# Transformer layer with rotary causal attention and a top-1 expert feed-forward

A Trainium2 kernel in raw Bass, and a series of changes to it. Each change is traced through the code, then its result is given.

The kernel pipelines 16 sequences of 256 tokens through attention and an expert layer; each engine runs its own queue over steps -2 to 17, and `due` decides from slot tables which sequence a piece of work belongs to. The tensor engine transposes x, projects it, forms one set of scores for the maxima ("a") and one for the probabilities ("b"), multiplies by V, and then computes the output projection, residual, routing and experts in PSUM. Fp32 values are split into bf16, float16 or float32r parts; the parts of q and k go through the DRAM tensor `plain`, from which the sync queue loads `k_plain`, `q_diag`, `q_plain` and `k_diag`, double-buffered by parity. The scalar, vector and pool engines share the exponentials, splits, normalisations and copies. Counting semaphores order the engines and the DMAs against each other, with `after` turning a sequence index into a count, and `x_in` rotating over five slots.

## The inputs

The reference program's inputs, by name, type and shape:

~~~text
L0_attn_x: float32 [16, 256, 128]
L0_attn_wq: float32 [128, 128]
L0_attn_bq: float32 [128]
L0_attn_wk: float32 [128, 128]
L0_attn_bk: float32 [128]
L0_attn_wv: float32 [128, 128]
L0_attn_bv: float32 [128]
L0_attn_wo: float32 [128, 128]
L0_attn_bo: float32 [128]
L0_ffn_wg: float32 [128, 8]
L0_ffn_W: float32 [8, 128, 128]
L0_ffn_b: float32 [8, 128]
~~~

## The kernel

This version passes the check below. Parts that the changes do not touch are left out, as marked.

~~~python
import numpy as np
import concourse.bass as bass
from concourse import mybir
from contextlib import ExitStack
B, S, D = 16, 256, 128
H, HD = 16, 8
E = 8
TOK_TILES = S // 128
CAPACITY = B * S // E
PAIRS, PH = 8, 2
BLK = 64
NBLK = S // BLK
TERMS = 6
KEPT = 5
Q_PARTS, K_PARTS = ((0, 1, 2), (3, 4), (5,)), ((0, 3, 5), (1, 4), (2,))
SCORE_ROWS = PH * HD * TERMS
MAX_ROWS = 3 * (H // 2)
ONE_ROW = SCORE_ROWS + MAX_ROWS
EPS = 1e-5
NEG = -3.0e9
BIG = float(2.0 ** 100)
SCALE = float(1.0 / np.sqrt(np.float32(HD)))
SHIFT = 20.0
PARTS = 3
V_ROWS = PH * PARTS + PH
G_OUT = V_ROWS * HD
V_ROW = PAIRS * HD
CHUNKS = [((0,), (2 * h, 2 * h + 1)) for h in range(4)]
CHUNKS += [((2,), (0, 1, 2, 3)), ((2,), (4, 5, 6, 7)), ((3,), tuple(range(PAIRS)))]
CHUNKS += [((1,), (2 * h, 2 * h + 1)) for h in range(4)]
NCH = len(CHUNKS)
B_CHUNKS = [(0, (2 * h, 2 * h + 1)) for h in range(4)] + [(1, (g,)) for g in range(PAIRS)]
NB = len(B_CHUNKS)
N_FIRST = 4
LOWS = "DPADPDADPDAP"
SLOTS = 64
PE_AT = dict(
# ... lines 38 to 42 left out
ACT_AT = dict(
# ... lines 44 to 46 left out
DVE_AT = dict(
# ... lines 48 to 51 left out
POOL_AT = dict(
    low=(129, 135, 136, 139, 141, 143, 145, 146, 148, 149, 150, 192), norm=(195, 196), rs1=202, parts=80, vparts=76,
    seen=211, rot=2, rest=(5, 6, 9), out=334)
LAST_AT = [dict(e=(286, 287, 301, 307), sel=(287, 331), add=337), dict()]
CONSTS = {}
def _layout():
    at = 0
    for name, w in (("ident", 128), ("before", 128), ("cos", S), ("sin", S), ("mask_a", BLK), ("mask_b", BLK),
                    ("stacked", BLK), ("head_is", PH), ("tie", E), ("max_sel", H // 2)):
        CONSTS[name] = (at, w)
        at += w
    return at
NCONST = _layout()
def width(j):
    return S - BLK * j
def group_columns(chunk):
    return sum(width(j) for j in chunk[0])
def columns_of(chunk):
    return group_columns(chunk) * len(chunk[1])
def parts_of(chunk):
    blocks, groups = chunk
    return [(j, g, group_columns(chunk) * i + sum(width(b) for b in blocks[:n]))
            for i, g in enumerate(groups) for n, j in enumerate(blocks)]
def b_width(k):
    return 192 if B_CHUNKS[k][0] == 0 else 448
def b_columns(k):
    return b_width(k) * len(B_CHUNKS[k][1])
def b_parts(k):
    t, groups = B_CHUNKS[k]
    blocks = ((1, 64, 64), (0, 0, 128)) if t == 0 else ((3, 192, 64), (2, 128, 128), (1, 128, 128), (0, 128, 128))
    return [(j, g, b_width(k) * i + sum(w for _, _, w in blocks[:n]), q, w)
            for i, g in enumerate(groups) for n, (j, q, w) in enumerate(blocks)]
def pv_tiles(k):
    t, groups = B_CHUNKS[k]
    blocks = (1, 0) if t == 0 else (3, 2, 1, 0)
    return [(g, j, n == 0, 256 * i + 128 * n) for i, g in enumerate(groups) for n, j in enumerate(blocks)]
def lows_of(who, k=NB):
    return LOWS[:k].count(who)
LOW_SEM = dict(D="low_dve", P="low_pool", A="low_act")
def layer_kernel(nc, x, wq, bq, wk, bk, wv, bv, wo, bo, wg, W, b, const, expert_rows, out):
    f32, fr, bf, hf = mybir.dt.float32, mybir.dt.float32r, mybir.dt.bfloat16, mybir.dt.float16
    ALU, ACT, AX = mybir.AluOpType, mybir.ActivationFunctionType, mybir.AxisListType
# ... lines 94 to 96 left out
    plain = nc.dram_tensor("plain_parts", shape, bf, kind="Internal").ap()
    with ExitStack() as ctx:
        def sb(name, shape, dt=f32):
            return ctx.enter_context(nc.sbuf_tensor(name, shape, dt))
        def pb(name, shape):
            return ctx.enter_context(nc.psum_tensor(name, shape, f32))
        def sem(name):
            return ctx.enter_context(nc.semaphore(name))
        cst = sb("cst", [128, NCONST])
        def C(name, rows=slice(0, 128)):
            at, w = CONSTS[name]
            return cst[rows, at:at + w]
# ... lines 109 to 126 left out
        rows_in = sb("rows_in", [E, E * 128])
        b_row = sb("b_row", [1, E * 128])
        route_rows = sb("route_rows", [128, E * 128], fr)
        ident_bf = sb("ident_bf", [128, 128], bf)
        mask_a_bf, mask_b_bf = sb("mask_a_bf", [128, BLK], bf), sb("mask_b_bf", [128, BLK], bf)
        stacked_bf = sb("stacked_bf", [128, BLK], bf)
        before_bf, ones_bf = sb("before_bf", [128, 128], bf), sb("ones_bf", [128, 128], bf)
        zero = sb("zero", [128, 1])
        one, minus_half = sb("one", [1, 128]), sb("minus_half", [128, 2])
        x_in = [sb(f"x_in{i}", [128, 2, 128]) for i in range(KEPT)]
        xt_hi = [sb(f"xt_hi{p}", [128, S], fr) for p in range(2)]
        xt_lo = [sb(f"xt_lo{p}", [128, S], fr) for p in range(2)]
        rot = sb("rot", [128, 2, S])
        rot_1, rot_2, rot_3 = (sb(f"rot_{i}", [128, 2, S], bf) for i in (1, 2, 3))
        rot_rest = sb("rot_rest", [128, 2, S])
        v_parts = sb("v_parts", [128, 2, PH, PARTS, V_ROW], bf)
        v_rest = sb("v_rest", [128, 2, 128])
        q_diag = [sb(f"q_diag{p}", [128, PAIRS, NBLK, PH, BLK], bf) for p in range(2)]
        k_plain = [sb(f"k_plain{p}", [128, PAIRS, S], bf) for p in range(2)]
# ... lines 146 to 148 left out
        max_rows = sb("max_rows", [2 * MAX_ROWS, S], bf)
        v_mov = [sb(f"v_mov{p}", [128, NBLK, V_ROWS, V_ROW], bf) for p in range(2)]
        k_diag = [sb(f"k_diag{p}", [128, PAIRS, NBLK, PH, BLK], bf) for p in range(2)]
        q_plain = [sb(f"q_plain{p}", [128, PAIRS, S], bf) for p in range(2)]
        pv_rows = sb("pv_rows", [128, 2, PAIRS, G_OUT])
        inv_den = sb("inv_den", [128, 2, H])
        two_parts, all_parts = sb("two_parts", [128, H, HD]), sb("all_parts", [128, H, HD])
        attn_rows = sb("attn_rows", [128, 2, 128])
        attn = sb("attn", [128, S])
        y_last = sb("y_last", [128, 2, 128])
        z1, z2 = sb("z1", [128, 2, 128]), sb("z2", [128, 2, 128])
        x1 = [sb(f"xn{p}", [128, 2, 128]) for p in range(2)]
        minus_mean = sb("minus_mean", [128, 2])
        y_sel, y_out = sb("y_sel", [128, 2, 128]), sb("y_out", [128, 2, 128])
        st1, mv1, rs1 = sb("st1", [128, 2, 6]), sb("mv1", [128, 2, 2]), sb("rs1", [128, 2])
        st2, mv2, rs2 = sb("st2", [128, 2, 6]), sb("mv2", [128, 2, 2]), sb("rs2", [128, 2])
        x1t_hi, x1t_lo = sb("x1t_hi", [128, S], fr), sb("x1t_lo", [128, S], fr)
        logits = sb("logits", [128, 2, E])
        top, below, e_gate = sb("top", [128, 2]), sb("below", [128, 2, E]), sb("e_gate", [128, 2, E])
# ... lines 168 to 175 left out
        ps_a, ps_b = [ps_ab[:, i, :] for i in range(2)], [ps_ab[:, i, :] for i in range(2, 4)]
        ps_pv = pb("ps_pv", [128, PAIRS, G_OUT])
        ps_m = pb("ps_m", [128, 2, 512])
        ps_n = pb("ps_n", [128, 512])
        y_and_x = ps_n[:, 0:2 * 128].rearrange("p (t f) -> p t f", t=2)
        ps_log = ps_n[:, 0:4 * E].rearrange("p (t w e) -> p t w e", t=2, w=2)
        ps_loc = ps_n[:, 32:32 + 2 * E].rearrange("p (t e) -> p t e", t=2)
        ps_route = ps_n[0:E, 64:64 + S]
        names = []
        names += """w_loaded vw_loaded ident_loaded late_loaded tables_loaded x_loaded parts_written
                    aops_loaded0 aops_loaded1 bops_loaded0 bops_loaded1 maxrows_loaded v_loaded
                    one_loaded stored""".split()
        names += """start_dve start_pool start_act swapped w_split consts_done bias_ps bias_done late_dve late_pe out_parted""".split()
        names += """xt_ready xh_done xl_done qk_ready roped rot_done""".split()
        names += """rot1_done rest_done rot2_done rot3_done""".split()
        names += """a_ready a_taken widened parted ex_ready maxrows_done v_ready v1_done vrest_done v2_done v3_done""".split()
        names += """b_ready exp_done subtracted low_dve low_pool low_act pv_ready""".split()
        names += """pv_copied den_done two_done all_done normed turned attn_done y_ready st1_done mv1_done ve1_done
                    rs1_done x1_done""".split()
# ... lines 195 to 199 left out
        def after(eng, name, t, per=1, k=0):
            n = t * per + k
            if isinstance(n, int):
                n = min(n, B * per)
                if n <= 0:
                    return
            eng.wait_ge(s_[name], n)
        def words(v):
            return v.bitcast(f32)
        def parts_free(eng, a):
            after(eng, "parts_written", a, PARTS_WRITTEN)
        def of_seq(v, t):
            return v[t] if isinstance(t, int) else v[bass.ds(t, 1)].squeeze(0)
        def diag_block(t, g, j):
            return t[:, g, j, :, :].rearrange("p h r -> p (h r)")
        def diag_rows(t, hl):
            n = HD * TERMS
            return t[n * hl:n * hl + n, :, :, hl, :].rearrange("p g j r -> p (g j) r")
        def head_rows(parts, hl):
            return parts[hl].rearrange("d t g (j r) -> (d t) (g j) r", r=BLK)
        def max_part(i):
            return max_parts[:, :, 0:2 * MAX_ROWS].rearrange("p j (half t m) -> p j half t m", half=2, t=3)[:, :, :, i, :]
        def by_half(t):
            return t[:, :, :].rearrange("p j (half m) -> p j half m", half=2)
        def expert_bank(d, t):
            return ps_ab[:, 2 * t:2 * t + 2, :] if is_step(d, B - 1) else ps_m
        def x1_of(d, p):
            return x_in[(B - 1) % KEPT] if is_step(d, B - 1) else x1[p]
        def gate_of(d):
            return gate_last if is_step(d, B - 1) else gate_kept
        def fine(buf, k):
            n = len(B_CHUNKS[k][1])
            return buf[:, k, :].rearrange("p (g x) -> p g x", g=n)[:, :, BLK:]
        def b_scores(k):
            return ps_b[k % 2][:, 0:b_columns(k)].rearrange("p (g x) -> p g x", x=b_width(k))
        def kept_probs(k):
            return probs[:, lows_of("P", k) % 2, 0:b_columns(k)].rearrange("p (g x) -> p g x", x=b_width(k))
        def low_ready(eng, c, k):
            after(eng, LOW_SEM[LOWS[k]], c, lows_of(LOWS[k]), lows_of(LOWS[k], k + 1))
        def bank_free(eng, c, k):
            if LOWS[k] == "P":
                after(eng, "exp_done", c, NB, k + 1)
            else:
                low_ready(eng, c, k)
        def is_step(s, which):
            return isinstance(s, int) and s == which
        def has(t):
            return not isinstance(t, int) or 0 <= t < B
        def maxima_bank(t, k):
            return (ps_a + ps_b)[k % 4] if is_step(t, 0) else ps_a[k % 2]
        def due(table, name, s, slot, p, half):
            at = table[name]
            for k, pos in enumerate(at if isinstance(at, tuple) else (at,)):
                for lag in range(6):
                    t = s + 2 - lag
                    where = LAST_AT[t - (B - 2)].get(name) if isinstance(t, int) and B - 2 <= t < B else None
                    place = pos if where is None else where[k] if isinstance(where, tuple) else where
                    if place == SLOTS * lag + slot and has(t):
                        yield k, t, (p + lag) % 2, half(2 - lag)
        block = ctx.enter_context(nc.Block())
        def all_steps(eng, step):
            for s in range(-2, B + 2):
                step(s, s % 2, lambda o: (s + o) // 2)
        W_LOADED, VW_LOADED, LATE_LOADED = 4 * 16, 3 * 16, 5 * 16
        PARTS_WRITTEN, OPS_LOADED = 2 * TERMS * 16, (1 + PH) * 16
        @block.sync
        def _(sp):
            sp.dma_start(cst[:, 0:128], const[:, 0:128]).then_inc(s_["ident_loaded"], 16)
            sp.dma_start(x_in[0][:, :, :], of_seq(x_t, 0)).then_inc(s_["x_loaded"], 16)
            for i, wa, ba in ((0, wq, bq), (2, wk, bk)):
                sp.dma_start(w_in[:, i, :], wa).then_inc(s_["w_loaded"], 16)
                sp.dma_start(bias_rows[:, i, :], ba.rearrange("(o n) -> o n", o=1)).then_inc(s_["w_loaded"], 16)
            sp.dma_start(w_in[:, 4, :], wv).then_inc(s_["vw_loaded"], 16)
            for i, a in ((4, bv), (5, bo)):
                sp.dma_start(bias_rows[:, i, :], a.rearrange("(o n) -> o n", o=1)).then_inc(s_["vw_loaded"], 16)
            sp.dma_start(cst[:, 128:NCONST], const[:, 128:NCONST]).then_inc(s_["tables_loaded"], 16)
            w = s_["late_loaded"]
            sp.dma_start(w_exp[:, :, :], W.rearrange("e f h -> f e h")).then_inc(w, 16)
            sp.dma_start(wo_in[:, :], wo).then_inc(w, 16)
            sp.dma_start(wg_in[:, :], wg).then_inc(w, 16)
            sp.dma_start(b_row[:, :], b.rearrange("(o e) f -> o (e f)", o=1)).then_inc(w, 16)
            sp.dma_start(rows_in[:, :], expert_rows[0:E, :]).then_inc(w, 16)
            def load_q_plain(b, p):
                qp = of_seq(plain, b)[0]
                sp.dma_start(q_plain[p][0:SCORE_ROWS, :, :], qp.rearrange("h d t g x -> (h d t) g x"))\
                    .then_inc(s_[f"bops_loaded{p}"], 16)
            def load_k_diag(b, p, hl):
                kp = of_seq(plain, b)[1]
                sp.dma_start(diag_rows(k_diag[p], hl), head_rows(kp, hl)).then_inc(s_[f"bops_loaded{p}"], 16)
            def step(s, p, half):
                n, a, b, c, d, e = s + 2, s + 1, s, s - 1, s - 2, s - 3
                q = 1 - p
                b_ahead = has(b) and not (is_step(s, 0) or is_step(s, 1))
                if has(n) and not is_step(s, -2):
                    after(sp, "xt_ready", n)
                    after(sp, "y_ready", n - KEPT + 1)
                    sp.dma_start(x_in[n % KEPT][:, :, :], of_seq(x_t, n)).then_inc(s_["x_loaded"], 16)
                if b_ahead:
                    after(sp, "b_ready", b - 2, NB, NB)
                    load_q_plain(b, p)
                def write(src, part, done):
                    if has(a):
                        after(sp, done, a, 1, 1)
                        for qk, taus in ((0, Q_PARTS[part]), (1, K_PARTS[part])):
                            for tau in taus:
                                sp.dma_start(of_seq(plain, a)[qk, :, :, tau].rearrange("h d g x -> (h d) (g x)"),
                                             src[:, qk, :]).then_inc(s_["parts_written"], 16)
                if not (is_step(s, -1) or is_step(s, 0)):
                    write(rot_1, 0, "rot1_done")
                if b_ahead:
                    load_k_diag(b, p, 0)
                write(rot_2, 1, "rot2_done")
                if b_ahead:
                    load_k_diag(b, p, 1)
                write(rot_3, 2, "rot3_done")
                if has(b) and not is_step(s, 0):
                    load_v(b, p)
                if has(a):
                    after(sp, "parts_written", a, PARTS_WRITTEN, PARTS_WRITTEN)
                    qp, kp = of_seq(plain, a)[0], of_seq(plain, a)[1]
                    if is_step(s, -1) or is_step(s, 0):
                        sp.wait_ge(s_["start_pool"], 1 + 2 * a)
                    after(sp, "a_ready", a - 2, NCH, NCH)
                    sp.dma_start(k_plain[q][0:SCORE_ROWS, :, :], kp.rearrange("h d t g x -> (h d t) g x"))\
                        .then_inc(s_[f"aops_loaded{q}"], 16)
                    for hl in range(PH):
                        sp.dma_start(diag_rows(q_diag[q], hl), head_rows(qp, hl)).then_inc(s_[f"aops_loaded{q}"], 16)
                    if is_step(s, -1) or is_step(s, 0):
                        if is_step(s, -1):
                            sp.wait_ge(s_["start_act"], 1)
                        else:
                            sp.wait_ge(s_["start_pool"], 4)
                        sp.dma_start(words(q_plain[q][ONE_ROW:ONE_ROW + 1, :, :].rearrange("p g x -> p (g x)")),
                                     expert_rows[E:E + 1, :]).then_inc(s_["one_loaded"], 16)
                        load_q_plain(a, q)
                        for hl in range(PH):
                            load_k_diag(a, q, hl)
                if is_step(s, 0):
                    load_v(b, p)
            def load_v(b, p):
                if is_step(b, 0):
                    sp.wait_ge(s_["start_pool"], 5)
                after(sp, "pv_ready", b - 2, NB, NB)
                after(sp, "v3_done", b, 1, 1)
                for jj in range(2):
                    for hl in range(PH):
                        sp.dma_start(v_mov[p][BLK * hl:BLK * hl + BLK, jj:NBLK:2, PARTS * hl:PARTS * hl + PARTS, :]
                                     .rearrange("r t i x -> r t (i x)"),
                                     v_parts[BLK * jj:BLK * jj + BLK, :, hl, :, :].rearrange("r t i x -> r t (i x)"))\
                            .then_inc(s_["v_loaded"], 16)
            all_steps(sp, step)
            for t in range(2):
                sp.wait_ge(s_["last_done"], t + 1)
                sp.dma_start(of_seq(out_t, B - 1)[:, t, :], y_last[:, t, :]).then_inc(s_["last_stored"], 16)
        @block.gpsimd
        def _(pool):
            def inverse_deviation(mv, rs, n, d):
                after(pool, f"mv{n}_done", d, 2, 2)
                pool.tensor_scalar(rs[:, :], mv[:, :, 1], EPS, None, ALU.add).then_inc(s_[f"ve{n}_done"], 1)
                after(pool, f"ve{n}_done", d, 1, 1)
                pool.tensor_tensor(rs[:, :], rs[:, :], minus_half[:, :], ALU.pow).then_inc(s_[f"rs{n}_done"], 1)
            def output(e):
# ... lines 362 to 367 left out
                for t in range(2):
                    last = pool.tensor_scalar(y_out[:, t, :], z2[:, t, :], minus_mean[:, t:t + 1], rs2[:, t:t + 1],
                                              ALU.add, ALU.mult)
                last.then_inc(s_["out_done"], 1)
                after(pool, "out_done", e, 1, 1)
                pool.dma_start(of_seq(out_t, e), y_out[:, :, :]).then_inc(s_["stored"], 16)
            def normalise(d, t):
                parts = pv_rows[:, t, :, 0:PH * PARTS * HD].rearrange("p g (h i x) -> p g h i x", h=PH, i=PARTS)
# ... lines 376 to 385 left out
            def split_low(c, k):
                after(pool, "exp_done", c, NB, k + 1)
                pool.tensor_tensor(fine(low, k), kept_probs(k), fine(high, k), ALU.subtract).then_inc(s_["low_pool"], 1)
# ... lines 389 to 393 left out
            def start_late():
                pool.wait_ge(s_["w_split"], 2)
                pool.memset(words(q_diag[1][:, :, :, :, :].rearrange("p g j h r -> p (g j h r)")), 0.0)
                pool.memset(words(k_plain[1][:, :, :].rearrange("p g x -> p (g x)")), 0.0).then_inc(s_["start_pool"], 1)
                pool.memset(seen[:, :], 0.0)
                pool.memset(words(k_diag[1][:, :, :, :, :].rearrange("p g j h r -> p (g j h r)")), 0.0)
                pool.memset(words(q_plain[1][:, :, :].rearrange("p g x -> p (g x)")), 0.0).then_inc(s_["start_pool"], 1)
            def start_products():
                pool.wait_ge(s_["rot3_done"], 2)
                for v in v_mov:
                    last = pool.memset(words(v[:, :, :, :].rearrange("p j i x -> p (j i x)")), 0.0)
                last.then_inc(s_["start_pool"], 1)
                for v in (high, low):
                    pool.memset(v[:, :, 0:BLK], 0.0)
                    last = pool.memset(v[:, 0:4, 256:256 + BLK], 0.0)
                last.then_inc(s_["start_pool"], 1)
            def step(s, p, half):
                for slot in range(SLOTS):
# ... lines 412 to 481 left out
        def _(act):
            def mark_heads(p):
# ... lines 484 to 489 left out
                for g in range(PAIRS):
                    at = PH * (g % 4)
                    last = act.activation(k_diag[p][rows, g, :, :, :],
                                          C("max_sel", rows)[:, at:at + PH].unsqueeze(1).unsqueeze(3)
                                          .broadcast_to([MAX_ROWS + 1, NBLK, PH, BLK]), ACT.Copy)
                last.then_inc(s_["start_act"], 1)
            def copy_products(c, t):
                after(act, "pv_ready", c, NB, NB if t else N_FIRST)
                after(act, "normed", c, 2, t - 1)
                act.activation(pv_rows[:, t, :, :], ps_pv[:, :, :], ACT.Copy).then_inc(s_["pv_copied"], 1)
            def write_part_1(n):
                after(act, "rot1_done", n, 1, 1)
                for qk, taus in ((0, Q_PARTS[0]), (1, K_PARTS[0])):
                    for tau in taus:
                        act.dma_start(of_seq(plain, n)[qk, :, :, tau].rearrange("h d g x -> (h d) (g x)"),
                                      rot_1[:, qk, :]).then_inc(s_["parts_written"], 16)
            def narrow_tables():
                act.wait_ge(s_["tables_loaded"], 16)
                for to, name in ((ident_bf, "ident"), (mask_a_bf, "mask_a"), (mask_b_bf, "mask_b"), (stacked_bf, "stacked"),
                                 (before_bf, "before")):
                    act.activation(to[:, :], C(name), ACT.Copy)
                act.activation(minus_ident[:, :], C("ident"), ACT.Copy, scale=-1.0).then_inc(s_["consts_done"], 1)
            act.wait_ge(s_["start_dve"], 1)
            act.activation(words(k_diag[0][:, :, :, :, :].rearrange("p g j h r -> p (g j h r)")),
                           zero[:, :].broadcast_to([128, PAIRS * S]), ACT.Copy)
            act.activation(words(q_plain[0][:, :, :].rearrange("p g x -> p (g x)")),
                           zero[:, :].broadcast_to([128, PAIRS * S // 2]), ACT.Copy).then_inc(s_["start_act"], 1)
            def step(s, p, half):
                for slot in range(SLOTS):
# ... lines 519 to 527 left out
                    for k, c, _, _ in due(ACT_AT, "low", *now):
                        if LOWS[k] == "A":
                            after(act, "subtracted", c, lows_of("A"), lows_of("A", k + 1))
                            act.activation(fine(low, k), b_scores(k), ACT.Copy).then_inc(s_["low_act"], 1)
                    for t, c, _, _ in due(ACT_AT, "copy", *now):
                        copy_products(c, t)
                    for _, d, _, _ in due(ACT_AT, "attn", *now):
                        after(act, "turned", d, 1, 1)
                        act.activation(attn[:, :], ps_n[:, 0:S], ACT.Copy).then_inc(s_["attn_done"], 1)
                    for _, d, _, _ in due(ACT_AT, "x1h", *now):
                        after(act, "x1t_ready", d, 1, 1)
                        act.activation(x1t_hi[:, :], ps_n[:, 0:S], ACT.Copy).then_inc(s_["x1h_done"], 1)
                    for _, n, pn, _ in due(ACT_AT, "xh", *now):
                        after(act, "xt_ready", n, 1, 1)
                        after(act, "v_ready", n - 2, 1, 1)
                        act.activation(xt_hi[pn][:, :], ps_m[:, 1, 0:S], ACT.Copy).then_inc(s_["xh_done"], 1)
                        if is_step(n, 0):
                            narrow_tables()
                        if is_step(n, 1):
                            write_part_1(0)
                            mark_heads(0)
                    for _, b, _, _ in due(ACT_AT, "v1", *now):
                        after(act, "v_ready", b, 1, 1)
                        after(act, "v_loaded", b, 4 * 16)
                        act.activation(v_parts[:, :, :, 0, :], ps_m[:, 0, 0:256].rearrange("p (t h x) -> p t h x", t=2, h=PH),
                                       ACT.Copy).then_inc(s_["v1_done"], 1)
                    for _, b, pb_, _ in due(ACT_AT, "maxrows", *now):
                        after(act, "ex_ready", b, 1, 1)
                        after(act, "maxrows_loaded", b, 2 * 16)
                        for jj in range(2):
                            last = act.activation(max_rows[:, :].rearrange("m (i jj r) -> m jj i r", i=2, jj=2)[:, jj],
                                                  ps_n[64 * jj:64 * jj + 2 * MAX_ROWS, 0:2 * BLK]
                                                  .rearrange("m (i r) -> m i r", i=2), ACT.Copy)
                        last.then_inc(s_["maxrows_done"], 1)
                        after(act, "maxrows_done", b, 1, 1)
                        after(act, "pv_ready", b - 2, NB, NB)
                        for half_at in range(2):
                            act.dma_start(q_plain[pb_][SCORE_ROWS:SCORE_ROWS + MAX_ROWS, 4 * half_at:4 * half_at + 4, :],
                                          max_rows[MAX_ROWS * half_at:MAX_ROWS * half_at + MAX_ROWS, :].unsqueeze(1)
                                          .broadcast_to([MAX_ROWS, 4, S])).then_inc(s_["maxrows_loaded"], 16)
                    for _, n, _, _ in due(ACT_AT, "rot1", *now):
                        after(act, "rot_done", n, 1, 1)
                        parts_free(act, n)
                        act.activation(rot_1[:, :, :], rot[:, :, :], ACT.Copy).then_inc(s_["rot1_done"], 1)
                        if is_step(n, 1):
                            write_part_1(1)
                            mark_heads(1)
                    for _, d, _, _ in due(ACT_AT, "egate", *now):
                        after(act, "below_done", d, 1, 1)
                        act.activation(e_gate[:, :, :], below[:, :, :], ACT.Exp).then_inc(s_["egate_done"], 1)
                    for _, d, _, _ in due(ACT_AT, "route", *now):
                        after(act, "loc_ready", d, 1, 1)
                        after(act, "kept_done", d, 1, 1)
                        if is_step(d, 0):
                            act.wait_ge(s_["late_dve"], 8)
                        act.activation(route[0:E, :], ps_route, ACT.Copy, bias=-BIG, scale=BIG).then_inc(s_["route_done"], 1)
            all_steps(act, step)
        @block.vector
        def _(dve):
            dve.memset(zero[:, :], 0.0).then_inc(s_["start_dve"], 1)
            dve.memset(one[:, :], 1.0)
            dve.wait_ge(s_["w_loaded"], W_LOADED)
            for i in (0, 2):
                for t, rows in ((w_in, 128), (bias_rows, 1)):
                    src, dst = (t[0:rows, i + o, :].rearrange("p (m two) -> p m two", two=2) for o in (0, 1))
                    dve.tensor_scalar(dst[:, :, 0], src[:, :, 1], -1.0, None, ALU.mult)
                    last = dve.tensor_copy(dst[:, :, 1], src[:, :, 0])
            last.then_inc(s_["swapped"], 1)
            def as_drawn(v):
                return v.rearrange("p (g h d) -> p g h d", g=PAIRS, h=PH)
            def group_last(v):
                return v.rearrange("p (h d g) -> p g h d", g=PAIRS, h=PH)
            dve.wait_ge(s_["swapped"], 1)
            for i in range(4):
                last = dve.tensor_copy(group_last(bias_turned[:, i, :]), as_drawn(bias_rows[:, i, :]))
            last.then_inc(s_["swapped"], 1)
            for i in range(4):
                last = dve.tensor_copy(group_last(w_hi[:, i, :]), as_drawn(w_in[:, i, :]))
            last.then_inc(s_["w_split"], 1)
            dve.wait_ge(s_["w_split"], 1)
            for i in range(4):
                last = dve.tensor_tensor(group_last(w_lo[:, i, :]), as_drawn(w_in[:, i, :]),
                                         group_last(w_hi[:, i, :].bitcast(f32)), ALU.subtract)
            last.then_inc(s_["w_split"], 1)
            def head_first(v):
                return v.rearrange("p (h g d) -> p g h d", g=PAIRS, h=PH)
            def split_wv():
                dve.wait_ge(s_["vw_loaded"], VW_LOADED)
                as_drawn_v = w_in[:, 4, :].rearrange("p (g h d) -> p g h d", g=PAIRS, h=PH)
                dve.tensor_copy(head_first(w_hi[:, 4, :]), as_drawn_v).then_inc(s_["w_split"], 1)
                dve.wait_ge(s_["w_split"], 3)
                dve.tensor_tensor(head_first(w_lo[:, 4, :]), as_drawn_v, head_first(w_hi[:, 4, :].bitcast(f32)), ALU.subtract)\
                    .then_inc(s_["w_split"], 1)
                dve.wait_ge(s_["bias_ps"], 1)
                dve.tensor_copy(bias_cols[:, :], ps_n[:, 0:5]).then_inc(s_["bias_done"], 1)
                dve.wait_ge(s_["bias_done"], 1)
                dve.wait_ge(s_["tables_loaded"], 16)
            def split_first():
                dve.wait_ge(s_["roped"], 1)
                dve.tensor_tensor(rot[:, :, :], rot_c[:, :, :], rot_s[:, :, :], ALU.add).then_inc(s_["rot_done"], 1)
                dve.wait_ge(s_["rot1_done"], 1)
                dve.tensor_tensor(rot_rest[:, :, :], rot[:, :, :], rot_1[:, :, :], ALU.subtract).then_inc(s_["rest_done"], 1)
                dve.wait_ge(s_["rest_done"], 1)
                dve.tensor_copy(rot_2[:, :, :], rot_rest[:, :, :]).then_inc(s_["rot2_done"], 1)
                dve.wait_ge(s_["rot2_done"], 1)
                dve.tensor_tensor(rot_3[:, :, :], rot_rest[:, :, :], rot_2[:, :, :], ALU.subtract).then_inc(s_["rot3_done"], 1)
# ... lines 634 to 674 left out
            def norm_stats(z, st, mv, n, done, d):
                after(dve, done, d, 1, 1)
                for t in range(2):
                    dve.bn_stats(st[:, t, :], z[:, t, :]).then_inc(s_[f"st{n}_done"], 1)
                for t in range(2):
                    after(dve, f"st{n}_done", d, 2, t + 1)
                    dve.bn_aggr(mv[:, t, :], st[:, t, :]).then_inc(s_[f"mv{n}_done"], 1)
            def add_experts(e, z2, p):
                if z2 is not z1:
                    after(dve, "out_done", e)
                for t in range(2):
                    after(dve, "moe_taken", e, 2, t + 1)
                    after(dve, "gk_done", e, 1, 1)
                    last = dve.scalar_tensor_tensor(out=z2[:, t, :], in0=y_sel[:, t, :], scalar=gate_of(e)[:, t:t + 1],
                                                    in1=x1_of(e, p)[:, t, :], op0=ALU.mult, op1=ALU.add)
                last.then_inc(s_["z2_done"], 1)
            def invert(c, t):
                after(dve, "pv_copied", c, 2, t + 1)
                after(dve, "normed", c, 2, t - 1)
                sums = pv_rows[:, t, :, PH * PARTS * HD:].rearrange("p g (h x) -> p g h x", h=PH)[:, :, :, 0]
                dve.reciprocal(inv_den[:, t, :].rearrange("p (g h) -> p g h", h=PH), sums).then_inc(s_["den_done"], 1)
            def select(d, t):
                after(dve, "moe_ready", d, 2, t + 1)
                dve.tensor_reduce(y_sel[:, t, :], expert_bank(d, t)[:, :, :].rearrange("p a (e f) -> p f (a e)", e=4),
                                  AX.X, ALU.max).then_inc(s_["moe_taken"], 1)
# ... lines 700 to 823 left out
        def _(pe):
            pe.wait_ge(s_["ident_loaded"], 16)
            def turn_bias():
                pe.wait_ge(s_["swapped"], 2)
                pe.wait_ge(s_["vw_loaded"], VW_LOADED)
                for i in range(5):
                    row = bias_turned[0:1, i, :] if i < 4 else bias_rows[0:1, 4, :]
                    mm = pe.matmul(ps_n[:, i:i + 1], row, one[0:1, 0:1], start=(i == 0), stop=True,
                                   skip_group_check=True)
                mm.then_inc(s_["bias_ps"], 1)
            def start_late():
                pe.wait_ge(s_["late_loaded"], LATE_LOADED)
                pe.wait_ge(s_["roped"], 2)
                pe.wait_ge(s_["bias_done"], 1)
                for e in range(E):
                    mm = pe.transpose(ps_m[:, e // 4, 128 * (e % 4):128 * (e % 4) + 128], w_exp[:, e, :], C("ident"))
                mm.then_inc(s_["late_pe"], 1)
                pe.wait_ge(s_["late_dve"], 1)
                pe.matmul(ps_n[:, 0:128], bv_wide[:, :], wo_in[:, :], start=True, stop=False)
                pe.matmul(ps_n[:, 0:128], one[0:1, :], bias_rows[0:1, 5, :], start=False, stop=True).then_inc(s_["late_pe"], 1)
                pe.wait_ge(s_["late_dve"], 5)
            def three(out, st, mv, start, stop):
                (sh, sl), (mh, ml) = st, mv
                pe.matmul(out, sh, mh, start=start, stop=False, skip_group_check=True)
                pe.matmul(out, sh, ml, start=False, stop=False, skip_group_check=True)
                return pe.matmul(out, sl, mh, start=False, stop=stop, skip_group_check=True)
            def expert_terms(d, t, h):
                o = expert_bank(d, t)[:, h, :].rearrange("p (e f) -> p e f", e=4)
                tok = slice(128 * t, 128 * t + 128)
                three(o, (x1t_hi[:, tok], x1t_lo[:, tok]), (we_hi[:, 4 * h:4 * h + 4, :], we_lo[:, 4 * h:4 * h + 4, :]),
                      True, False)
            def expert_route(d, t, h):
                return pe.matmul(expert_bank(d, t)[:, h, :], route[:, 128 * t:128 * t + 128],
                                 route_rows[:, 512 * h:512 * h + 512], start=False, stop=True, skip_group_check=True)
# ... lines 858 to 871 left out
            def last_experts(d):
                for h in range(2):
                    expert_terms(d, 1, h)
                after(pe, "route_done", d, 1, 1)
                for t in range(2):
                    for h in range(2):
                        mm = expert_route(d, t, h)
                    mm.then_inc(s_["moe_ready"], 1)
            def masks_a(dst, chunk):
                blocks, groups = chunk
                at = width(blocks[0]) - BLK
                v = dst[:, 0:columns_of(chunk)].rearrange("p (g x) -> p g x", g=len(groups))[:, :, at:at + BLK]
                rows = mask_a_bf[:, :].unsqueeze(1).broadcast_to([128, len(groups), BLK])
                return pe.matmul(v, ident_bf[:, :], rows, start=True, stop=False, skip_group_check=True)
            def masks_b(k):
                v = b_scores(k)[:, :, 0:2 * BLK].rearrange("p g (i x) -> p g i x", i=2)
                rows = mask_b_bf[:, :].unsqueeze(1).unsqueeze(1).broadcast_to([128, len(B_CHUNKS[k][1]), 2, BLK])
                return pe.matmul(v, ident_bf[:, :], rows, start=True, stop=False, skip_group_check=True)
            def step(s, p, half):
                for slot in range(SLOTS):
                    now = s, slot, p, half
                    for k, c, q, turn in due(PE_AT, "b", *now):
# ... lines 894 to 902 left out
                        for j, g, col, at, w in b_parts(k):
                            mm = pe.matmul(ps_b[k % 2][:, col:col + w], diag_block(k_diag[q], g, j),
                                           q_plain[q][:, g, at:at + w], start=False, stop=True, skip_group_check=True)
                        mm.then_inc(s_["b_ready"], 1)
                    for k, c, _, _ in due(PE_AT, "sub", *now):
                        if LOWS[k] == "A":
# ... lines 909 to 922 left out
                    for k, c, q, _ in due(PE_AT, "pv", *now):
# ... lines 924 to 932 left out
                        for g, j, first, at in pv_tiles(k):
                            for i, part in enumerate((high, low)):
                                mm = pe.matmul(ps_pv[:, g, :].rearrange("p (i x) -> p i x", i=V_ROWS), part[:, k, at:at + 128],
                                               v_mov[q][:, j, :, HD * g:HD * g + HD], start=(first and i == 0), stop=True,
                                               skip_group_check=True)
                        mm.then_inc(s_["pv_ready"], 1)
                    for _, b, _, _ in due(PE_AT, "ex", *now):
                        after(pe, "parted", b, 4, 4)
# ... lines 941 to 954 left out
                            mm = pe.transpose(ps_n[:, 128 * t:128 * t + 128], attn_rows[:, t, :], C("ident"))
                        mm.then_inc(s_["turned"], 1)
                    for _, d, _, _ in due(PE_AT, "y", *now):
                        after(pe, "attn_done", d, 1, 1)
                        for t in range(2):
                            pe.matmul(ps_n[:, 128 * t:128 * t + 128], attn[:, 128 * t:128 * t + 128], wo_in[:, :],
                                      start=(t == 0), stop=False, skip_group_check=True)
                            pe.matmul(ps_n[:, 128 * t:128 * t + 128], rows_1[:, :], out_rows[:, :],
                                      start=False, stop=False, skip_group_check=True)
                        for t in range(2):
                            mm = pe.matmul(ps_n[:, 128 * t:128 * t + 128], C("ident"), x_in[d % KEPT][:, t, :],
                                           start=False, stop=True, skip_group_check=True)
                        mm.then_inc(s_["y_ready"], 1)
                    for _, d, pd, _ in due(PE_AT, "x1t", *now):
                        after(pe, "x1_done", d, 2, 2)
                        for t in range(2):
                            mm = pe.transpose(ps_n[:, 128 * t:128 * t + 128], x1_of(d, pd)[:, t, :], C("ident"))
                        mm.then_inc(s_["x1t_ready"], 1)
                    for _, b, pb_, _ in due(PE_AT, "v", *now):
                        if is_step(b, 0):
# ... lines 975 to 978 left out
                            mm = three(ps_m[:, 0, tok], (xt_hi[pb_][:, tok], xt_lo[pb_][:, tok]),
                                       (w_hi[:, 4, :], w_lo[:, 4, :]), t == 0, t == 1)
                        mm.then_inc(s_["v_ready"], 1)
                    for _, n, _, _ in due(PE_AT, "xt", *now):
                        after(pe, "x_loaded", n, 16, 16)
                        if is_step(n, 1):
                            pe.wait_ge(s_["roped"], 1)
                        after(pe, "moe_taken", n - 5, 2, 2)
                        for t in range(2):
                            mm = pe.transpose(ps_m[:, 1, 128 * t:128 * t + 128], x_in[n % KEPT][:, t, :], C("ident"))
                        mm.then_inc(s_["xt_ready"], 1)
                    for _, n, pn, _ in due(PE_AT, "qk", *now):
                        if is_step(n, 0):
                            turn_bias()
                        after(pe, "xl_done", n, 1, 1)
                        after(pe, "vrest_done", n - 2, 1, 1)
                        if is_step(n, 0):
                            pe.wait_ge(s_["w_split"], 2)
                        for i in range(2):
# ... lines 998 to 1030 left out
    def put(name, v, rows=slice(0, 128)):
        at, w = CONSTS[name]
        c[rows, at:at + w] = v
# ... lines 1034 to 1053 left out
_INS = ['L0_attn_x', 'L0_attn_wq', 'L0_attn_bq', 'L0_attn_wk', 'L0_attn_bk', 'L0_attn_wv', 'L0_attn_bv', 'L0_attn_wo',
        'L0_attn_bo', 'L0_ffn_wg', 'L0_ffn_W', 'L0_ffn_b']
def kernel(**inputs):
# ... lines 1057 to 1067 left out
    for name, a in arrays.items():
        args.append(nc.dram_tensor(name, a.shape, _mybir.dt.from_np(a.dtype), kind="ExternalInput").ap())
    args.append(nc.dram_tensor("out_0_dram", (B, S, D), _mybir.dt.float32, kind="ExternalOutput").ap())
# ... lines 1071 to 1074 left out
~~~

## The check

Each version is built for the chip and then run in the instruction-level simulator with its race detector on. The run must end, and the outputs must be finite and agree with the reference within bounds. A version can fail by a data race (a PSUM bank conflict among them), a semaphore race, a deadlock, NaN or inf, wrong values, a read of memory that it has not written, or a refusal by the build. The simulator fills memory that was never written with NaN and refuses most reads of bytes that still belong to an earlier tile.

## Change 1, to the kernel above

~~~diff
--- before.py
+++ after.py
@@ -224,7 +224,7 @@
         def expert_bank(d, t):
             return ps_ab[:, 2 * t:2 * t + 2, :] if is_step(d, B - 1) else ps_m
         def x1_of(d, p):
-            return x_in[(B - 1) % KEPT] if is_step(d, B - 1) else x1[p]
+            return x_in[(B - 2) % KEPT] if is_step(d, B - 1) else x1[p]
         def gate_of(d):
             return gate_last if is_step(d, B - 1) else gate_kept
         def fine(buf, k):
@@ -279,42 +279,30 @@
             sp.dma_start(wg_in[:, :], wg).then_inc(w, 16)
             sp.dma_start(b_row[:, :], b.rearrange("(o e) f -> o (e f)", o=1)).then_inc(w, 16)
             sp.dma_start(rows_in[:, :], expert_rows[0:E, :]).then_inc(w, 16)
-            def load_q_plain(b, p):
-                qp = of_seq(plain, b)[0]
+            def load_b(b, p):
+                kp, qp = of_seq(plain, b)[1], of_seq(plain, b)[0]
                 sp.dma_start(q_plain[p][0:SCORE_ROWS, :, :], qp.rearrange("h d t g x -> (h d t) g x"))\
                     .then_inc(s_[f"bops_loaded{p}"], 16)
-            def load_k_diag(b, p, hl):
-                kp = of_seq(plain, b)[1]
-                sp.dma_start(diag_rows(k_diag[p], hl), head_rows(kp, hl)).then_inc(s_[f"bops_loaded{p}"], 16)
+                for hl in range(PH):
+                    sp.dma_start(diag_rows(k_diag[p], hl), head_rows(kp, hl)).then_inc(s_[f"bops_loaded{p}"], 16)
             def step(s, p, half):
                 n, a, b, c, d, e = s + 2, s + 1, s, s - 1, s - 2, s - 3
                 q = 1 - p
-                b_ahead = has(b) and not (is_step(s, 0) or is_step(s, 1))
                 if has(n) and not is_step(s, -2):
                     after(sp, "xt_ready", n)
                     after(sp, "y_ready", n - KEPT + 1)
                     sp.dma_start(x_in[n % KEPT][:, :, :], of_seq(x_t, n)).then_inc(s_["x_loaded"], 16)
-                if b_ahead:
-                    after(sp, "b_ready", b - 2, NB, NB)
-                    load_q_plain(b, p)
-                def write(src, part, done):
-                    if has(a):
+                if has(a):
+                    def write(src, part, done):
                         after(sp, done, a, 1, 1)
                         for qk, taus in ((0, Q_PARTS[part]), (1, K_PARTS[part])):
                             for tau in taus:
                                 sp.dma_start(of_seq(plain, a)[qk, :, :, tau].rearrange("h d g x -> (h d) (g x)"),
                                              src[:, qk, :]).then_inc(s_["parts_written"], 16)
-                if not (is_step(s, -1) or is_step(s, 0)):
-                    write(rot_1, 0, "rot1_done")
-                if b_ahead:
-                    load_k_diag(b, p, 0)
-                write(rot_2, 1, "rot2_done")
-                if b_ahead:
-                    load_k_diag(b, p, 1)
-                write(rot_3, 2, "rot3_done")
-                if has(b) and not is_step(s, 0):
-                    load_v(b, p)
-                if has(a):
+                    if not (is_step(s, -1) or is_step(s, 0)):
+                        write(rot_1, 0, "rot1_done")
+                    write(rot_2, 1, "rot2_done")
+                    write(rot_3, 2, "rot3_done")
                     after(sp, "parts_written", a, PARTS_WRITTEN, PARTS_WRITTEN)
                     qp, kp = of_seq(plain, a)[0], of_seq(plain, a)[1]
                     if is_step(s, -1) or is_step(s, 0):
@@ -331,22 +319,21 @@
                             sp.wait_ge(s_["start_pool"], 4)
                         sp.dma_start(words(q_plain[q][ONE_ROW:ONE_ROW + 1, :, :].rearrange("p g x -> p (g x)")),
                                      expert_rows[E:E + 1, :]).then_inc(s_["one_loaded"], 16)
-                        load_q_plain(a, q)
+                        load_b(a, q)
+                if has(b) and not (is_step(s, 0) or is_step(s, 1)):
+                    after(sp, "pv_ready", b - 2, NB, NB)
+                    load_b(b, p)
+                if has(b):
+                    if is_step(s, 0):
+                        sp.wait_ge(s_["start_pool"], 5)
+                    after(sp, "pv_ready", b - 2, NB, NB)
+                    after(sp, "v3_done", b, 1, 1)
+                    for jj in range(2):
                         for hl in range(PH):
-                            load_k_diag(a, q, hl)
-                if is_step(s, 0):
-                    load_v(b, p)
-            def load_v(b, p):
-                if is_step(b, 0):
-                    sp.wait_ge(s_["start_pool"], 5)
-                after(sp, "pv_ready", b - 2, NB, NB)
-                after(sp, "v3_done", b, 1, 1)
-                for jj in range(2):
-                    for hl in range(PH):
-                        sp.dma_start(v_mov[p][BLK * hl:BLK * hl + BLK, jj:NBLK:2, PARTS * hl:PARTS * hl + PARTS, :]
-                                     .rearrange("r t i x -> r t (i x)"),
-                                     v_parts[BLK * jj:BLK * jj + BLK, :, hl, :, :].rearrange("r t i x -> r t (i x)"))\
-                            .then_inc(s_["v_loaded"], 16)
+                            sp.dma_start(v_mov[p][BLK * hl:BLK * hl + BLK, jj:NBLK:2, PARTS * hl:PARTS * hl + PARTS, :]
+                                         .rearrange("r t i x -> r t (i x)"),
+                                         v_parts[BLK * jj:BLK * jj + BLK, :, hl, :, :].rearrange("r t i x -> r t (i x)"))\
+                                .then_inc(s_["v_loaded"], 16)
             all_steps(sp, step)
             for t in range(2):
                 sp.wait_ge(s_["last_done"], t + 1)
~~~

The change merges the q_plain and k_diag loads into load_b, issued after the part writes behind a pv_ready wait, moves the v_mov loads last, and points x1_of at another x_in slot. Two things are to be checked: whether load_b's new place and wait order it after all earlier reads without a wait cycle, and whether x_in[(B - 2) % KEPT] has no pending reader when the last x1 is written.

`load_b(b, p)` rewrites `q_plain[p]` rows 0:96 and `k_diag[p]`, last read by the "b" matmuls of sequence b-2. `after(sp, "pv_ready", b - 2, NB, NB)` waits for 12(b-1) increments, every product chunk through b-2. Each chunk multiplies `high` and `low`, which are made from that chunk's scores, so those matmuls have ended. In step s the waits ahead of the load concern `xt_ready` through s+1, `y_ready` through s-3, the rotation parts of s+1, `a_ready` through s-1 and `pv_ready` through s-2. `POOL_AT` puts `rot=2` and `rest=(5, 6, 9)` for s+1 in step s-1, and `low` for s from 129 on, in step s and the next. None of this needs the scores of s, so no cycle forms; the `v_mov` loads keep both their waits.

`x_in[(B - 2) % KEPT]` is `x_in[4]`, holding sequence 14, and the last load, sequence 15, goes to `x_in[0]`. Its last reader is the residual matmul for d = 14. The last x1 is normalised from y of d = 15, and the Trainium skill's TensorE page has matmuls complete in program order. Slot 4 has no pending reader.

Verdict: it passes the check.

Result: the version passed the check.

## Change 2, on top of change 1

~~~diff
--- before.py
+++ after.py
@@ -224,7 +224,7 @@
         def expert_bank(d, t):
             return ps_ab[:, 2 * t:2 * t + 2, :] if is_step(d, B - 1) else ps_m
         def x1_of(d, p):
-            return x_in[(B - 2) % KEPT] if is_step(d, B - 1) else x1[p]
+            return x_in[(B - 1) % KEPT] if is_step(d, B - 1) else x1[p]
         def gate_of(d):
             return gate_last if is_step(d, B - 1) else gate_kept
         def fine(buf, k):
@@ -289,7 +289,6 @@
                 n, a, b, c, d, e = s + 2, s + 1, s, s - 1, s - 2, s - 3
                 q = 1 - p
                 if has(n) and not is_step(s, -2):
-                    after(sp, "xt_ready", n)
                     after(sp, "y_ready", n - KEPT + 1)
                     sp.dma_start(x_in[n % KEPT][:, :, :], of_seq(x_t, n)).then_inc(s_["x_loaded"], 16)
                 if has(a):
~~~

The change returns x1_of to x_in[(B - 1) % KEPT] and drops the sync queue's xt_ready wait before each x_in load, leaving the y_ready wait. Two things are to be checked: whether the y_ready wait alone covers every earlier read of the x_in slot being refilled, and whether each count of x_loaded that the transposes await still proves that their own load has landed.

`x_in[n % KEPT]` last held sequence n-5. `after(sp, "y_ready", n - KEPT + 1)` waits for n-4 increments, so the residual matmul of n-5 has finished, and its transposes came earlier in the same sequence's chain. The bytes are covered. `x_in[(B - 1) % KEPT]` is slot 0, whose reader, the residual matmul for 15, precedes the last x1.

`x_loaded` rises by 16 per load, and the transposes for n wait for 16(n+1). Load 0 is issued in the prologue. Step -2 issues nothing on the sync queue. In step -1, n = 1 and the `y_ready` count is -3, so `after` returns without a wait and load 1 is issued while load 0 may still be in flight. The tensor engine's wait for 16, before the transposes of sequence 0, can then be met by increments of both loads.

The Trainium skill's DMA page says that two DMAs in flight on one semaphore can fill a count before the first has landed. The transposes may read `x_in[0]` too early: a semaphore race on `x_loaded`.

Verdict: it fails with a semaphore race.

Result: the version failed with a semaphore race.

~~~text
SemaphoreRace: SP (I-67) increments semaphore 105:x_loaded from 16 to 32 and is not ordered after PE (I-4889)'s wait for it >= 16, which can be met by SP (I-53) (incremented it to 16) and also by this update: on hardware the wait may pass after either.
~~~

## Change 3, on top of change 1

~~~diff
--- before.py
+++ after.py
@@ -11,7 +11,6 @@
 BLK = 64
 NBLK = S // BLK
 TERMS = 6
-KEPT = 5
 Q_PARTS, K_PARTS = ((0, 1, 2), (3, 4), (5,)), ((0, 3, 5), (1, 4), (2,))
 SCORE_ROWS = PH * HD * TERMS
 MAX_ROWS = 3 * (H // 2)
@@ -133,7 +132,7 @@
         before_bf, ones_bf = sb("before_bf", [128, 128], bf), sb("ones_bf", [128, 128], bf)
         zero = sb("zero", [128, 1])
         one, minus_half = sb("one", [1, 128]), sb("minus_half", [128, 2])
-        x_in = [sb(f"x_in{i}", [128, 2, 128]) for i in range(KEPT)]
+        x_in = sb("x_in", [128, 2, 128])
         xt_hi = [sb(f"xt_hi{p}", [128, S], fr) for p in range(2)]
         xt_lo = [sb(f"xt_lo{p}", [128, S], fr) for p in range(2)]
         rot = sb("rot", [128, 2, S])
@@ -155,7 +154,7 @@
         two_parts, all_parts = sb("two_parts", [128, H, HD]), sb("all_parts", [128, H, HD])
         attn_rows = sb("attn_rows", [128, 2, 128])
         attn = sb("attn", [128, S])
-        y_last = sb("y_last", [128, 2, 128])
+        x_res, y_last = sb("x_res", [128, 2, 128]), sb("y_last", [128, 2, 128])
         z1, z2 = sb("z1", [128, 2, 128]), sb("z2", [128, 2, 128])
         x1 = [sb(f"xn{p}", [128, 2, 128]) for p in range(2)]
         minus_mean = sb("minus_mean", [128, 2])
@@ -182,7 +181,7 @@
         ps_loc = ps_n[:, 32:32 + 2 * E].rearrange("p (t e) -> p t e", t=2)
         ps_route = ps_n[0:E, 64:64 + S]
         names = []
-        names += """w_loaded vw_loaded ident_loaded late_loaded tables_loaded x_loaded parts_written
+        names += """w_loaded vw_loaded ident_loaded late_loaded tables_loaded x_loaded res_loaded parts_written
                     aops_loaded0 aops_loaded1 bops_loaded0 bops_loaded1 maxrows_loaded v_loaded
                     one_loaded stored""".split()
         names += """start_dve start_pool start_act swapped w_split consts_done bias_ps bias_done late_dve late_pe out_parted""".split()
@@ -224,7 +223,7 @@
         def expert_bank(d, t):
             return ps_ab[:, 2 * t:2 * t + 2, :] if is_step(d, B - 1) else ps_m
         def x1_of(d, p):
-            return x_in[(B - 2) % KEPT] if is_step(d, B - 1) else x1[p]
+            return x_res if is_step(d, B - 1) else x1[p]
         def gate_of(d):
             return gate_last if is_step(d, B - 1) else gate_kept
         def fine(buf, k):
@@ -265,7 +264,7 @@
         @block.sync
         def _(sp):
             sp.dma_start(cst[:, 0:128], const[:, 0:128]).then_inc(s_["ident_loaded"], 16)
-            sp.dma_start(x_in[0][:, :, :], of_seq(x_t, 0)).then_inc(s_["x_loaded"], 16)
+            sp.dma_start(x_in[:, :, :], of_seq(x_t, 0)).then_inc(s_["x_loaded"], 16)
             for i, wa, ba in ((0, wq, bq), (2, wk, bk)):
                 sp.dma_start(w_in[:, i, :], wa).then_inc(s_["w_loaded"], 16)
                 sp.dma_start(bias_rows[:, i, :], ba.rearrange("(o n) -> o n", o=1)).then_inc(s_["w_loaded"], 16)
@@ -290,8 +289,10 @@
                 q = 1 - p
                 if has(n) and not is_step(s, -2):
                     after(sp, "xt_ready", n)
-                    after(sp, "y_ready", n - KEPT + 1)
-                    sp.dma_start(x_in[n % KEPT][:, :, :], of_seq(x_t, n)).then_inc(s_["x_loaded"], 16)
+                    sp.dma_start(x_in[:, :, :], of_seq(x_t, n)).then_inc(s_["x_loaded"], 16)
+                if has(d):
+                    after(sp, "y_ready", d)
+                    sp.dma_start(x_res[:, :, :], of_seq(x_t, d)).then_inc(s_["res_loaded"], 16)
                 if has(a):
                     def write(src, part, done):
                         after(sp, done, a, 1, 1)
@@ -948,8 +949,9 @@
                                       start=(t == 0), stop=False, skip_group_check=True)
                             pe.matmul(ps_n[:, 128 * t:128 * t + 128], rows_1[:, :], out_rows[:, :],
                                       start=False, stop=False, skip_group_check=True)
+                        after(pe, "res_loaded", d, 16, 16)
                         for t in range(2):
-                            mm = pe.matmul(ps_n[:, 128 * t:128 * t + 128], C("ident"), x_in[d % KEPT][:, t, :],
+                            mm = pe.matmul(ps_n[:, 128 * t:128 * t + 128], C("ident"), x_res[:, t, :],
                                            start=False, stop=True, skip_group_check=True)
                         mm.then_inc(s_["y_ready"], 1)
                     for _, d, pd, _ in due(PE_AT, "x1t", *now):
@@ -972,7 +974,7 @@
                             pe.wait_ge(s_["roped"], 1)
                         after(pe, "moe_taken", n - 5, 2, 2)
                         for t in range(2):
-                            mm = pe.transpose(ps_m[:, 1, 128 * t:128 * t + 128], x_in[n % KEPT][:, t, :], C("ident"))
+                            mm = pe.transpose(ps_m[:, 1, 128 * t:128 * t + 128], x_in[:, t, :], C("ident"))
                         mm.then_inc(s_["xt_ready"], 1)
                     for _, n, pn, _ in due(PE_AT, "qk", *now):
                         if is_step(n, 0):
~~~

The change replaces the rotating x_in buffers with a single one and reloads each sequence into a new x_res for the residual matmul, which x1_of also uses for the last sequence. Two things are to be checked: whether every x_res load is reached on the sync queue without waiting on work behind the residual matmul, and whether x_in and x_res are rewritten only after their last readers.

The load of `x_res` for d stands in sync step d+2, behind `after(sp, "xt_ready", n)` with n = d+4, which needs the transposes through d+3. `POOL_AT` has `rot=2` and `norm=(195, 196)`: in step d+1 the pool queue reaches the rotation of d+3 at slot 2 and the normalisation of d at slots 3 and 4. That rotation needs the transposes of d+3, while y of d needs `normed` and `turned`. Those transposes therefore come before the residual matmul of d. Step d+1 of the sync queue waits for `xt_ready` of d+2, `y_ready` of d-2, rotation parts of d+2, `a_ready` of d, `pv_ready` of d-1 and `v3_done` of d+1, none of them behind y of d.

`x_in` is now read only by the transposes, and load n waits until `xt_ready` is n, so the transposes of n-1 have ended. `x_res` is refilled for d after `y_ready` reaches d, when the residual matmul of d-1 has ended. Both rules also keep one load in flight per semaphore. Load d = 15 is the last, so x1 of 15 overwrites `x_res` only after y of 15 has read it.

Verdict: it passes the check.

Result: the version passed the check.

## Change 4, on top of change 1

~~~diff
--- before.py
+++ after.py
@@ -224,7 +224,7 @@
         def expert_bank(d, t):
             return ps_ab[:, 2 * t:2 * t + 2, :] if is_step(d, B - 1) else ps_m
         def x1_of(d, p):
-            return x_in[(B - 2) % KEPT] if is_step(d, B - 1) else x1[p]
+            return x_in[(B - 1) % KEPT] if is_step(d, B - 1) else x1[p]
         def gate_of(d):
             return gate_last if is_step(d, B - 1) else gate_kept
         def fine(buf, k):
@@ -288,12 +288,13 @@
             def step(s, p, half):
                 n, a, b, c, d, e = s + 2, s + 1, s, s - 1, s - 2, s - 3
                 q = 1 - p
+                b_ahead = has(b) and not (is_step(s, 0) or is_step(s, 1))
                 if has(n) and not is_step(s, -2):
                     after(sp, "xt_ready", n)
                     after(sp, "y_ready", n - KEPT + 1)
                     sp.dma_start(x_in[n % KEPT][:, :, :], of_seq(x_t, n)).then_inc(s_["x_loaded"], 16)
-                if has(a):
-                    def write(src, part, done):
+                def write(src, part, done):
+                    if has(a):
                         after(sp, done, a, 1, 1)
                         for qk, taus in ((0, Q_PARTS[part]), (1, K_PARTS[part])):
                             for tau in taus:
~~~

The change computes b_ahead in step, defines write at the level of step with the has(a) test inside its body, and returns x1_of to x_in[(B - 1) % KEPT]. Two things are to be checked: whether the write calls and the aops_loaded loads that follow the definition run in every step that needs them, and whether that x_in slot has no pending reader when x1 overwrites it.

`def write(src, part, done):` now stands at the level of `step`, with `if has(a):` as the first statement of its body. The next lines, from `if not (is_step(s, -1) or is_step(s, 0)):` through `load_b(a, q)`, keep their indentation, which is the level of that body. They have become part of `write`, including all its calls. Nothing outside calls it, so the sync queue writes no parts and issues none of the `aops_loaded` loads.

For sequence 0 only `write_part_1(0)` on the scalar queue still runs: three q terms and three k terms, 6 × 16 = 96 on `parts_written`. `PARTS_WRITTEN` is 192. At "rot1" for n = 1, `parts_free(act, n)` waits for 192, and the missing 96 were `rot_2` and `rot_3`. The scalar queue, a strict FIFO, stops there; `rot1_done` stays at 1 and the splitting of sequence 1 waits for 2. Without `k_plain` and `q_diag` no first scores form, so `a_ready` stays 0 under its waiters.

`x_in[(B - 1) % KEPT]` is slot 0, read before the last x1, and is harmless. The kernel deadlocks.

Verdict: it deadlocks.

Result: the version deadlocked.

~~~text
DeadlockException: Deadlock detected!
simulate(): machine quiescent with 53 timeline(s) still parked — deadlock:
  core 0 I-1388: parked on SemWait { wait: SyncWait { sync_type: semaphore, id: 106, ant_name: Some("parts_written"), wait_mode: sem_ge_imm, wait_value: Some(192), wait_reg: None }, receive_overhead_ns: 8 }
  core 0 I-1390: parked on DeviceAcquire { device: Engine { engine: Activation, component: WAIT_STAGE }, role: OTHER, parts: DeviceParts { mask: 65535, mode: 0 } }
  core 0 I-279: parked on SemWait { wait: SyncWait { sync_type: semaphore, id: 132, ant_name: Some("rot1_done"), wait_mode: sem_ge_imm, wait_value: Some(2), wait_reg: None }, receive_overhead_ns: 8 }
[cut]
~~~

## Change 5, on top of change 1

~~~diff
--- before.py
+++ after.py
@@ -224,7 +224,7 @@
         def expert_bank(d, t):
             return ps_ab[:, 2 * t:2 * t + 2, :] if is_step(d, B - 1) else ps_m
         def x1_of(d, p):
-            return x_in[(B - 2) % KEPT] if is_step(d, B - 1) else x1[p]
+            return x_in[(B - 1) % KEPT] if is_step(d, B - 1) else x1[p]
         def gate_of(d):
             return gate_last if is_step(d, B - 1) else gate_kept
         def fine(buf, k):
@@ -540,18 +540,12 @@
                                        ACT.Copy).then_inc(s_["v1_done"], 1)
                     for _, b, pb_, _ in due(ACT_AT, "maxrows", *now):
                         after(act, "ex_ready", b, 1, 1)
-                        after(act, "maxrows_loaded", b, 2 * 16)
-                        for jj in range(2):
-                            last = act.activation(max_rows[:, :].rearrange("m (i jj r) -> m jj i r", i=2, jj=2)[:, jj],
-                                                  ps_n[64 * jj:64 * jj + 2 * MAX_ROWS, 0:2 * BLK]
-                                                  .rearrange("m (i r) -> m i r", i=2), ACT.Copy)
+                        after(act, "b_ready", b - 2, NB, NB)
+                        for half_at in range(2):
+                            last = act.activation(q_plain[pb_][SCORE_ROWS:ONE_ROW, 4 * half_at:4 * half_at + 4, :],
+                                                  ps_n[SCORE_ROWS:ONE_ROW, S * half_at:S * half_at + S].unsqueeze(1)
+                                                  .broadcast_to([MAX_ROWS, 4, S]), ACT.Copy)
                         last.then_inc(s_["maxrows_done"], 1)
-                        after(act, "maxrows_done", b, 1, 1)
-                        after(act, "pv_ready", b - 2, NB, NB)
-                        for half_at in range(2):
-                            act.dma_start(q_plain[pb_][SCORE_ROWS:SCORE_ROWS + MAX_ROWS, 4 * half_at:4 * half_at + 4, :],
-                                          max_rows[MAX_ROWS * half_at:MAX_ROWS * half_at + MAX_ROWS, :].unsqueeze(1)
-                                          .broadcast_to([MAX_ROWS, 4, S])).then_inc(s_["maxrows_loaded"], 16)
                     for _, n, _, _ in due(ACT_AT, "rot1", *now):
                         after(act, "rot_done", n, 1, 1)
                         parts_free(act, n)
~~~

The change has the scalar engine copy the maxima from ps_n straight into q_plain, without max_rows and its DMAs, after a b_ready wait, and restores x1_of's slot. Two things are to be checked: whether the ex matmuls leave the maxima in ps_n at rows SCORE_ROWS:ONE_ROW and the columns now read, and whether every wait for these rows names a semaphore that is still incremented.

`SCORE_ROWS` is 96 and `ONE_ROW` is 120, so the two copies read `ps_n` rows 96:120 in columns 0:256 and 256:512. The "ex" matmuls are unchanged. The deleted reader took their result from rows 0:48 and 64:112, columns 0:128: 2 × 48 × 128 = 12288 values, exactly 24 × 512, all the maxima. Inside the box now read those maxima fill only rows 96:112 of columns 0:128. For sequence 0 the wider writers of `ps_n`, the transposes and matmuls behind "turned", "y" and "x1t", depend on the scores that these rows feed. The first copy therefore reads PSUM that was never written. A chip would hand back leftover bytes as maxima.

`maxrows_done` keeps its increment, but the two DMAs took with them 32 increments of `maxrows_loaded` per sequence. In the version it starts from, only that semaphore told the "b" matmuls that the rows had landed, and the tensor queue is untouched, so its wait could not be met. This second fault comes later: the copy for sequence 0 precedes those matmuls.

Verdict: it reads memory that it has not written, or goes out of bounds.

Result: the version read memory that it had not written, or went out of bounds.

~~~text
RuntimeError: Attempt to read data for psum tensor ps_n (id: 4) accessed memory that's partially uninitialized
~~~
